# A change to a kernel

A Trainium2 kernel in raw Bass. Each change is traced through the code before it is run; then its result is given, and at the end why.

## The inputs

From the reference program:

~~~python
kernel_name = 'mk_recurrent_d1_jaxref_r4_5c8bf4'
~~~

The reference program's inputs, by name, type and shape:

~~~text
L0_attn_x: float32 [8, 512, 256]
L0_attn_W1q: float32 [256, 256]
L0_attn_b1q: float32 [256]
L0_attn_W2q: float32 [256, 256]
L0_attn_b2q: float32 [256]
L0_attn_W1k: float32 [256, 256]
L0_attn_b1k: float32 [256]
L0_attn_W2k: float32 [256, 256]
L0_attn_b2k: float32 [256]
L0_attn_W1v: float32 [256, 256]
L0_attn_b1v: float32 [256]
L0_attn_W2v: float32 [256, 256]
L0_attn_b2v: float32 [256]
L0_attn_ln_w: float32 [256]
L0_attn_ln_b: float32 [256]
L0_ffn_W1: float32 [1024, 256]
L0_ffn_b1: float32 [1024]
L0_ffn_W2: float32 [256, 1024]
L0_ffn_b2: float32 [256]
~~~

## The kernel

This version passes the check below. Parts that the changes do not touch are left out, as marked.

~~~python
import concourse.bass as bass
from concourse import mybir
from contextlib import ExitStack
FP32 = mybir.dt.float32
FP32R = mybir.dt.float32r
ALU = mybir.AluOpType
ACT = mybir.ActivationFunctionType
P = 128
B, T, C = 8, 512, 256
F = 4 * C
TT = T // P
CK = C // P
FT = F // P
EPS = 1e-5
INV_SCALE = 1.0 / float((C * T) ** 0.5)
FULL = (("hi", "hi"), ("lo", "hi"), ("hi", "lo"))
AT_L1, AT_F1, AT_K, AT_V, AT_D, AT_Y0, AT_S, AT_Y1, AT_O = 0, 6, 14, 16, 18, 19, 20, 24, 28
FILLS, BANKS = 32, 8
AT_NONE = (26, 27)
AT_X0 = 2
S_COLS = [T - j * P for j in range(TT)]
S_AT = [sum(S_COLS[:j]) for j in range(TT)]
COL_B1, COL_B2, COL_F1 = 0, 6, 10
ROW_B2V, ROW_F2, ROW_LNW, ROW_LNB = range(4)
WARM_UP = 9
def gated_block(nc, x, x_t, x_norm_rows, w_qkv, w1t, w2t, cols, rows, out):
    ctx = ExitStack()
    with ctx:
        def sb(name, shape, dt=FP32):
            return ctx.enter_context(nc.sbuf_tensor(name, shape, dt))
        def sem(name):
            return ctx.enter_context(nc.semaphore(name))
        ident = sb("ident", [P, P])
        ones = sb("ones", [P, P])
        ones_r = sb("ones_r", [P, P], FP32R)
        causal = sb("causal", [P, P])
        neg_half = sb("neg_half", [P, TT])
# ... lines 38 to 43 left out
        w1q = sb("w1q", [P, CK, F], FP32R)
        w2q = sb("w2q", [P, FT, C], FP32R)
        abs_sum = sb("abs_sum", [P, 2])
        thr = sb("thr", [P, 2])
        neg_thr = sb("neg_thr", [P, 2])
        x_all = sb("x_all", [P, B, TT, C])
        xn = sb("xn", [P, TT, C])
        y = sb("y", [P, TT, C])
        gw = sb("gw", [P, TT, C])
        v32 = sb("v32", [P, TT, C])
        v = {"hi": sb("v_hi", [P, TT, C], FP32R), "lo": sb("v_lo", [P, TT, C], FP32R)}
        x_stats = sb("x_stats", [P, TT, 6])
        x_part = sb("x_part", [P, 4, TT])
        x_norm = sb("x_norm", [P, 2, TT])
        x_mean, x_rstd = x_norm[:, 0], x_norm[:, 1]
        x_var = sb("x_var", [P, TT])
# ... lines 60 to 75 left out
        s32 = sb("s32", [P, sum(S_COLS)])
        s = {"hi": sb("s_hi", [P, sum(S_COLS)], FP32R), "lo": sb("s_lo", [P, sum(S_COLS)], FP32R)}
        bank = [ctx.enter_context(nc.psum_tensor(f"bank{n}", [P, T], FP32)) for n in range(BANKS)]
        GAMMA = (bank[4][:, 0:1], bank[5][:, 0:1])
        FOLD_Z, FOLD_DW, FOLD_D = bank[7][:, 0:CK], bank[7][:, CK:2 * CK], bank[7][:, 2 * CK:2 * CK + 1]
        RAW1, RAW2 = B - 4, B - 2
        raw1 = x_all[:, RAW1:RAW1 + 2].rearrange("p a t c -> p (a t c)")
        raw2 = x_all[:, RAW2:RAW2 + 2].rearrange("p a t c -> p (a t c)")
        flags = s32[:, 0:F]
        abs_out = r["lo"][:, 0:4].rearrange("p a t -> p (a t)")
        x0_loaded = [sem(f"x0_loaded{h}") for h in range(2)]
        x_loaded, cols_loaded, rows_loaded = sem("x_loaded"), sem("cols_loaded"), sem("rows_loaded")
        qkv_loaded = [sem(f"qkv_loaded{n}") for n in range(6)]
        raw1_loaded, raw2_loaded = sem("raw1_loaded"), sem("raw2_loaded")
        ident_zero, consts_made, causal_filled = sem("ident_zero"), sem("consts_made"), sem("causal_filled")
        ones_rounded = sem("ones_rounded")
        w_hi_made, w_split, w2v_hi_made, w2v_split = (
            sem("w_hi_made"), sem("w_split"), sem("w2v_hi_made"), sem("w2v_split"))
        folded, fold_hi_made, fold_read = sem("folded"), sem("fold_hi_made"), sem("fold_read")
        abs_summed, gamma_summed, thr_made = sem("abs_summed"), sem("gamma_summed"), sem("thr_made")
        flags_made, w1_quantized, w2_quantized = sem("flags_made"), sem("w1_quantized"), sem("w2_quantized")
        x_stats_made, x_var_made, x_rstd_made, xn_made = (
            sem("x_stats_made"), sem("x_var_made"), sem("x_rstd_made"), sem("xn_made"))
        xT_summed, l1_summed, f1_summed, z_summed, d_summed, v_summed, y_summed, s_summed, o_summed = (
            sem(n) for n in ("xT_summed", "l1_summed", "f1_summed", "z_summed", "d_summed", "v_summed", "y_summed",
                             "s_summed", "o_summed"))
        l1_whole, f1_whole = sem("l1_whole"), sem("f1_whole")
        d_read, v_read, y_read, s_read, o_read = (
            sem(n) for n in ("d_read", "v_read", "y_read", "s_read", "o_read"))
        xT_loaded, x_norm_stored, x_norm_loaded = sem("xT_loaded"), sem("x_norm_stored"), sem("x_norm_loaded")
        xT_centred, xT_normalised = sem("xT_centred"), sem("xT_normalised")
        xT_hi_made, xT_split = sem("xT_hi_made"), sem("xT_split")
        g_split, r_split = sem("g_split"), sem("r_split")
# ... lines 109 to 116 left out
        STAGES = ((AT_L1, 6, g_split, 6, 0), (AT_F1, FT, r_split, FT, 0), (AT_K, 2, z_split, 2, 0),
# ... lines 118 to 120 left out
        def reading_of(at):
            if at in AT_NONE:
                at -= BANKS
            for first, fills, read, per_batch, before in STAGES:
                if first <= at < first + fills:
                    return read, per_batch, before + at - first + 1
        block = ctx.enter_context(nc.Block())
        @block.sync
        def _(sp):
            def load_x(b):
                sp.dma_start(x_all[:, b], x[b].rearrange("(t p) c -> p t c", p=P)).then_inc(x_loaded, 16)
            def load_square(n):
                sp.dma_start(raw_qkv[:, n], w_qkv[n].rearrange("(k p) c -> p k c", p=P)).then_inc(qkv_loaded[n], 16)
            sp.dma_start(x_all[:, 0, 0:2], x[0, 0:2 * P].rearrange("(t p) c -> p t c", p=P)).then_inc(x0_loaded[0], 16)
            load_square(3)
            load_square(4)
            load_square(0)
            load_square(1)
            sp.dma_start(raw1.rearrange("p (k f) -> p k f", k=CK),
                         w1t.rearrange("(k p) f -> p k f", p=P)).then_inc(raw1_loaded, 16)
            load_square(2)
            sp.dma_start(raw2.rearrange("p (f c) -> p f c", f=FT),
                         w2t.rearrange("(f p) c -> p f c", p=P)).then_inc(raw2_loaded, 16)
            load_square(5)
            for b in range(1, RAW1):
                if b > 1:
                    sp.wait_ge(x_loaded, 16 * b - 16)
                load_x(b)
            def load_xT(b):
                sp.dma_start(xT32, x_t[b].rearrange("(k p) t -> p k t", p=P)).then_inc(xT_loaded, 16)
            def spread_x_norm(b):
                sp.wait_ge(x_rstd_made, b + 1)
                sp.dma_start(x_norm_rows[b], x_norm[:]).then_inc(x_norm_stored, 16)
                sp.wait_ge(x_norm_stored, 16 * b)
                sp.dma_start(x_norm_all, x_norm_rows[b].rearrange("(o p) n t -> o (p n t)", o=1).broadcast_to((P, 2 * T))
                             ).then_inc(x_norm_loaded, 16)
            load_xT(1)
            sp.wait_ge(xT_summed, CK)
            spread_x_norm(1)
            sp.wait_ge(w1_quantized, 2)
            sp.wait_ge(w2_quantized, 2)
            with sp.Fori(RAW1, B) as b:
                sp.wait_ge(x_loaded, 16 * b - 16)
                load_x(b)
            def store(b, t, tiles, ready):
                sp.wait_ge(out_made, ready)
                sp.dma_start(out[b, t * P:(t + tiles) * P].rearrange("(t p) c -> p t c", p=P),
                             x_all[:, b, t:t + tiles]).then_inc(stored, 16)
            with sp.Fori(1, B - 1) as i:
                sp.wait_ge(gb_made, 2 * i)
                load_xT(i + 1)
                store(i - 1, 0, 2, 2 * i - 1)
                store(i - 1, 2, 2, 2 * i)
                spread_x_norm(i + 1)
            store(B - 2, 0, 2, 2 * B - 3)
            store(B - 2, 2, 2, 2 * B - 2)
            store(B - 1, 0, 2, 2 * B - 1)
            store(B - 1, 2, 1, 2 * B)
            store(B - 1, 3, 1, 2 * B + 1)
            sp.wait_ge(stored, 16 * (2 * B + 1))
        @block.gpsimd
        def _(pool):
            nc.gpsimd.memset(ident[:], 0.0).then_inc(ident_zero, 1)
            nc.gpsimd.memset(neg_half[:], -0.5).then_inc(consts_made, 1)
            pool.wait_ge(ident_zero, 1)
            nc.gpsimd.affine_select(out=ident[:], in_=ident[:], compare_op=ALU.not_equal, fill=1.0, base=0,
                                    pattern=[[-1, P]], channel_multiplier=1).then_inc(consts_made, 1)
            nc.gpsimd.memset(ones[:], 1.0).then_inc(consts_made, 1)
            nc.gpsimd.memset(causal[:], INV_SCALE).then_inc(causal_filled, 1)
            pool.wait_ge(causal_filled, 1)
            nc.gpsimd.affine_select(out=causal[:], in_=causal[:], compare_op=ALU.is_ge, fill=0.0, base=0,
                                    pattern=[[1, P]], channel_multiplier=-1).then_inc(consts_made, 1)
            def x_rstd_of(b):
                pool.wait_ge(x_var_made, b + 1)
                nc.gpsimd.tensor_tensor(x_rstd, x_var[:], neg_half[:], ALU.pow).then_inc(x_rstd_made, 1)
            pool.wait_ge(consts_made, 4)
            x_rstd_of(0)
            pool.wait_ge(qkv_loaded[5], 16)
            nc.gpsimd.tensor_copy(w["hi"][:, 4], raw_qkv[:, 5]).then_inc(w2v_hi_made, 1)
            pool.wait_ge(w2v_hi_made, 1)
            nc.gpsimd.tensor_tensor(w["lo"][:, 4], raw_qkv[:, 5], w["hi"][:, 4].bitcast(FP32),
                                    ALU.subtract).then_inc(w2v_split, 1)
            def xT_normalise(b):
                pool.wait_ge(xT_loaded, 16 * b)
                pool.wait_ge(x_norm_loaded, 16 * b)
                for k in range(CK):
                    half = xT32[:, k].rearrange("q (t p) -> q t p", t=TT)
                    nc.gpsimd.tensor_tensor(half, half, x_mean_all, ALU.subtract).then_inc(xT_centred, 1)
                    pool.wait_ge(xT_centred, CK * (b - 1) + k + 1)
                    nc.gpsimd.tensor_tensor(half, half, x_rstd_all, ALU.mult).then_inc(xT_normalised, 1)
            def batch(i, last=False):
                if not last:
                    x_rstd_of(i + 1)
                    xT_normalise(i + 1)
                pool.wait_ge(v_hi_made, i + 1)
                nc.gpsimd.tensor_tensor(v["lo"][:], v32[:], v["hi"][:].bitcast(FP32),
                                        ALU.subtract).then_inc(v_split, 1)
                def offset(t, tiles, n, gate):
                    part = slice(t, t + tiles)
                    pool.wait_ge(*gate)
                    nc.gpsimd.tensor_tensor(y[:, part], y[:, part], row[:, ROW_LNB:ROW_LNB + 1].broadcast_to((P, tiles, C)),
                                            ALU.mult).then_inc(gb_part, 1)
                    pool.wait_ge(gb_part, 2 * i + n)
                    nc.gpsimd.tensor_tensor(x_all[:, i, part], x_all[:, i, part], y[:, part],
                                            ALU.add).then_inc(gb_made, 1)
                def o_rstd_of(h):
                    half = slice(2 * h, 2 * h + 2)
                    pool.wait_ge(o_var_made, 2 * i + h + 1)
                    nc.gpsimd.tensor_tensor(o_rstd[:, half], o_var[:, half], neg_half[:, half],
                                            ALU.pow).then_inc(o_rstd_made, 1)
                if last:
                    pool.wait_ge(silu_made, 2 * i + 1)
                    nc.gpsimd.tensor_tensor(gw[:, 0:2], y[:, 0:2], row[:, ROW_LNW:ROW_LNW + 1].broadcast_to((P, 2, C)),
                                            ALU.mult).then_inc(last_gw_made, 1)
                    offset(0, 2, 1, (last_gw_made, 1))
                    offset(2, 1, 2, (gw_made, 2 * i + 1))
                    o_rstd_of(0)
                    offset(3, 1, 3, (gw_made, 2 * i + 2))
                else:
                    offset(0, 2, 1, (gw_made, 2 * i + 1))
                    offset(2, 2, 2, (gw_made, 2 * i + 2))
                    o_rstd_of(0)
                o_rstd_of(1)
            pool.wait_ge(rows_loaded, 16)
            batch(0)
            with pool.Fori(1, B - 1) as i:
                batch(i)
            batch(B - 1, last=True)
        @block.scalar
        def _(act):
            act.dma_start(x_all[:, 0, 2:4], x[0, 2 * P:T].rearrange("(t p) c -> p t c", p=P)).then_inc(x0_loaded[1], 16)
            act.dma_start(col[:], cols).then_inc(cols_loaded, 16)
            def weight_hi(n, raw):
                act.wait_ge(qkv_loaded[raw], 16)
                nc.scalar.copy(w["hi"][:, n], raw_qkv[:, raw]).then_inc(w_hi_made, 1)
            def abs_sum_of(n, raw, loaded):
                act.wait_ge(loaded, 16)
                if n:
                    act.wait_ge(abs_summed, n)
                nc.scalar.activation(abs_out, raw, ACT.Abs, accum_out=abs_sum[:, n:n + 1]).then_inc(abs_summed, 1)
            def xT_hi(b):
                act.wait_ge(f1_summed, 8 * b)
                for k in range(CK):
                    act.wait_ge(xT_normalised, CK * (b - 1) + k + 1)
                    nc.scalar.copy(xT["hi"][:, k], xT32[:, k]).then_inc(xT_hi_made, 1)
            weight_hi(0, 0)
            weight_hi(1, 1)
            act.dma_start(row[:], rows.rearrange("(o r) c -> o r c", o=1).broadcast_to((P, 4, C))).then_inc(rows_loaded, 16)
            for k in range(CK):
                act.wait_ge(xT_summed, k + 1)
                nc.scalar.copy(xT["hi"][:, k], bank[AT_X0 + k][:]).then_inc(xT_hi_made, 1)
            act.wait_ge(folded, 1)
            nc.scalar.copy(w["hi"][:, 3].rearrange("p k c -> p (k c)"), bank[6][:]).then_inc(fold_hi_made, 1)
            abs_sum_of(0, raw1, raw1_loaded)
            weight_hi(2, 2)
            act.wait_ge(cols_loaded, 16)
            def batch(i, first=False, last=False):
                for m in range(6):
                    act.wait_ge(l1_summed, 6 * i + m + 1)
                    b1 = col[:, COL_B1 + m:COL_B1 + m + 1]
                    pre = bank[(AT_L1 + m) % BANKS]
                    nc.scalar.activation(g["hi"][:, m], pre[:], ACT.Gelu, bias=b1)
                    nc.scalar.activation(pre[:], pre[:], ACT.Gelu, bias=b1).then_inc(l1_whole, 1)
                    if first and m == 2:
                        abs_sum_of(1, raw2, raw2_loaded)
                for f in range(FT):
                    act.wait_ge(f1_summed, 8 * i + f + 1)
                    if first and f == 0:
                        act.wait_ge(abs_summed, 2)
                    b1 = col[:, COL_F1 + f:COL_F1 + f + 1]
                    pre = bank[(AT_F1 + f) % BANKS]
                    nc.scalar.activation(r["hi"][:, f], pre[:], ACT.Relu, bias=b1)
                    nc.scalar.activation(pre[:], pre[:], ACT.Relu, bias=b1).then_inc(f1_whole, 1)
                if first:
                    act.wait_ge(fold_read, 1)
                for k in range(CK):
                    act.wait_ge(z_summed, 2 * i + k + 1)
                    nc.scalar.activation(z["hi"][:, k], bank[(AT_K + k) % BANKS][:], ACT.Identity,
                                         bias=z_bias[:, k:k + 1]).then_inc(z_hi_made, 1)
                if not last:
                    xT_hi(i + 1)
                act.wait_ge(v_read, 2 * i + 2)
                nc.scalar.copy(v["hi"][:], v32[:]).then_inc(v_hi_made, 1)
                def silu(t, tiles, ready):
                    act.wait_ge(y_read, ready)
                    nc.scalar.activation(y[:, t:t + tiles], y[:, t:t + tiles], ACT.Silu).then_inc(silu_made, 1)
                silu(0, 2, 3 * i + 1)
                for j in range(TT):
                    act.wait_ge(s_read, 4 * i + j + 1)
                    at = slice(S_AT[j], S_AT[j] + S_COLS[j])
                    nc.scalar.copy(s["hi"][:, at], s32[:, at]).then_inc(s_hi_made, 1)
                if not last:
                    silu(2, 2, 3 * i + 3)
                else:
                    silu(2, 1, 3 * i + 2)
                    silu(3, 1, 3 * i + 3)
# ... lines 317 to 321 left out
        def _(dve):
            STEPS = TT + 5
            HALF_STEPS = 2 + 5
            def aggregate(stats, part, mean, var, steps, ready, made, tiles=slice(0, TT)):
                even_mean, even_sq, odd_mean, odd_sq = (stats[:, tiles, n] for n in (1, 2, 4, 5))
                part, mean, var = part[:, :, tiles], mean[:, tiles], var[:, tiles]
                dve.wait_ge(steps, ready)
                nc.vector.tensor_tensor(part[:, 0], even_mean, odd_mean, ALU.add).then_inc(steps, 1)
                nc.vector.tensor_tensor(part[:, 1], even_mean, odd_mean, ALU.subtract).then_inc(steps, 1)
                nc.vector.scalar_tensor_tensor(part[:, 2], even_sq, C * EPS, odd_sq, ALU.add, ALU.add).then_inc(steps, 1)
                dve.wait_ge(steps, ready + 3)
                nc.vector.tensor_scalar(mean, part[:, 0], 0.5, None, ALU.mult).then_inc(steps, 1)
                nc.vector.scalar_tensor_tensor(part[:, 3], part[:, 1], 0.25, part[:, 1], ALU.mult, ALU.mult).then_inc(steps, 1)
                dve.wait_ge(steps, ready + 5)
                nc.vector.scalar_tensor_tensor(var, part[:, 2], 1.0 / C, part[:, 3], ALU.mult, ALU.add).then_inc(made, 1)
            def x_statistics(b, first=False, second=False):
                if not first:
                    dve.wait_ge(x_loaded, 16 * b)
                    if not second:
                        dve.wait_ge(x_norm_stored, 16 * b - 16)
                for t in range(TT):
                    if first and t % 2 == 0:
                        dve.wait_ge(x0_loaded[t // 2], 16)
                    nc.vector.bn_stats(x_stats[:, t], x_all[:, b, t]).then_inc(x_stats_made, 1)
                aggregate(x_stats, x_part, x_mean, x_var, x_stats_made, STEPS * b + TT, x_var_made)
            def x_normalise0():
                dve.wait_ge(x_rstd_made, 1)
                for t in range(TT):
                    nc.vector.tensor_scalar(xn[:, t], x_all[:, 0, t], x_mean[:, t:t + 1], x_rstd[:, t:t + 1],
                                            ALU.subtract, ALU.mult).then_inc(xn_made, 1)
            def xT_lo(b, src):
                for k in range(CK):
                    dve.wait_ge(xT_hi_made, 2 * b + k + 1)
                    nc.vector.tensor_tensor(xT["lo"][:, k], src[k], xT["hi"][:, k].bitcast(FP32),
                                            ALU.subtract).then_inc(xT_split, 1)
            x_statistics(0, first=True)
            x_normalise0()
            def split_weight(n):
                dve.wait_ge(w_hi_made, n + 1)
                nc.vector.tensor_tensor(w["lo"][:, n], raw_qkv[:, n], w["hi"][:, n].bitcast(FP32),
                                        ALU.subtract).then_inc(w_split, 1)
            split_weight(0)
            split_weight(1)
            xT_lo(0, [bank[AT_X0 + k][:] for k in range(CK)])
            dve.wait_ge(consts_made, 4)
            nc.vector.tensor_copy(ones_r[:], ones[:]).then_inc(ones_rounded, 1)
            def thresholds(n, total):
                dve.wait_ge(gamma_summed, n + 1)
                nc.vector.tensor_scalar(thr[:, n:n + 1], total, 0.5 / (C * F), 0.5 * EPS,
                                        ALU.mult, ALU.add).then_inc(thr_made, 1)
                nc.vector.tensor_scalar(neg_thr[:, n:n + 1], total, -0.5 / (C * F), -0.5 * EPS,
                                        ALU.mult, ALU.add).then_inc(thr_made, 1)
            def quantise(n, raw, quant, done):
                dve.wait_ge(thr_made, 2 * n + 2)
                for h in range(2):
                    part = slice(h * F, (h + 1) * F)
                    if n or h:
                        dve.wait_ge(done if h else w1_quantized, 1 if h else 2)
                    nc.vector.tensor_scalar(flags, raw[:, part], neg_thr[:, n:n + 1], None,
                                            ALU.is_lt).then_inc(flags_made, 1)
                    dve.wait_ge(flags_made, 2 * n + h + 1)
                    nc.vector.scalar_tensor_tensor(quant[:, part], raw[:, part], thr[:, n:n + 1], flags,
                                                   ALU.is_gt, ALU.subtract).then_inc(done, 1)
            dve.wait_ge(fold_hi_made, 1)
            nc.vector.tensor_tensor(w["lo"][:, 3].rearrange("p k c -> p (k c)"), bank[6][:],
                                    w["hi"][:, 3].rearrange("p k c -> p (k c)").bitcast(FP32),
                                    ALU.subtract).then_inc(fold_read, 1)
            split_weight(2)
            thresholds(0, GAMMA[0])
            quantise(0, raw1, w1q[:].rearrange("p a b -> p (a b)"), w1_quantized)
            dve.wait_ge(folded, 2)
            nc.vector.tensor_copy(z_bias[:], FOLD_Z)
            nc.vector.tensor_copy(d_const[:], FOLD_D)
            nc.vector.tensor_copy(d_weight[:], FOLD_DW).then_inc(fold_read, 1)
            dve.wait_ge(rows_loaded, 16)
            dve.wait_ge(cols_loaded, 16)
            def batch(i, first=False, last=False):
                if not (first or last):
                    x_statistics(i + 1)
                def g_lo(m):
                    dve.wait_ge(l1_whole, 6 * i + m + 1)
                    nc.vector.tensor_tensor(g["lo"][:, m], bank[(AT_L1 + m) % BANKS][:], g["hi"][:, m].bitcast(FP32),
                                            ALU.subtract).then_inc(g_split, 1)
                g_lo(0)
                g_lo(1)
# ... lines 407 to 409 left out
                nc.vector.tensor_scalar(e32[:], bank[(AT_L1 + 2) % BANKS][:], d_weight[:, 0:1], None,
                                        ALU.mult).then_inc(e_half, 1)
                g_lo(2)
                dve.wait_ge(l1_whole, 6 * i + 4)
                dve.wait_ge(e_half, i + 1)
                nc.vector.scalar_tensor_tensor(e32[:], bank[(AT_L1 + 3) % BANKS][:], d_weight[:, 1:2], e32[:],
                                               ALU.mult, ALU.add).then_inc(e_made, 1)
                g_lo(3)
                g_lo(4)
                g_lo(5)
                if first:
                    x_statistics(1, second=True)
                dve.wait_ge(e_made, i + 1)
                nc.vector.tensor_copy(e["hi"][:], e32[:]).then_inc(e_hi_made, 1)
                dve.wait_ge(e_hi_made, i + 1)
                nc.vector.tensor_tensor(e["lo"][:], e32[:], e["hi"][:].bitcast(FP32), ALU.subtract).then_inc(e_split, 1)
                if first:
                    thresholds(1, GAMMA[1])
                    quantise(1, raw2, w2q[:].rearrange("p a b -> p (a b)"), w2_quantized)
                for f in range(FT):
                    dve.wait_ge(f1_whole, 8 * i + f + 1)
                    nc.vector.tensor_tensor(r["lo"][:, f], bank[(AT_F1 + f) % BANKS][:], r["hi"][:, f].bitcast(FP32),
                                            ALU.subtract).then_inc(r_split, 1)
                for k in range(CK):
                    dve.wait_ge(z_hi_made, 2 * i + k + 1)
                    nc.vector.scalar_tensor_tensor(z["lo"][:, k], bank[(AT_K + k) % BANKS][:], z_bias[:, k:k + 1],
                                                   z["hi"][:, k].bitcast(FP32), ALU.add, ALU.subtract).then_inc(z_split, 1)
                for n in range(2):
                    dve.wait_ge(v_summed, 2 * i + n + 1)
# ... lines 439 to 448 left out
                def gate(t, tiles, n):
                    part = slice(t, t + tiles)
                    dve.wait_ge(silu_made, 2 * i + n)
                    nc.vector.tensor_tensor(gw[:, part], y[:, part], row[:, ROW_LNW:ROW_LNW + 1].broadcast_to((P, tiles, C)),
                                            ALU.mult).then_inc(gw_made, 1)
# ... lines 454 to 473 left out
                def s_lo(j):
                    dve.wait_ge(s_hi_made, 4 * i + j + 1)
                    at = slice(S_AT[j], S_AT[j] + S_COLS[j])
                    nc.vector.tensor_tensor(s["lo"][:, at], s32[:, at], s["hi"][:, at].bitcast(FP32),
                                            ALU.subtract).then_inc(s_split, 1)
# ... lines 479 to 486 left out
                def bn_stats(t):
                    dve.wait_ge(o_summed, 4 * i + t + 1)
                    nc.vector.bn_stats(o_stats[:, t], bank[(AT_O + t) % BANKS][:, 0:C]).then_inc(o_stats_made, 1)
                def centre(tiles):
                    for t in tiles:
                        nc.vector.scalar_tensor_tensor(gw[:, t], bank[(AT_O + t) % BANKS][:, 0:C], o_mean[:, t:t + 1],
                                                       gw[:, t], ALU.subtract, ALU.mult).then_inc(o_read, 1)
# ... lines 494 to 501 left out
                def statistics(h):
                    for t in (2 * h, 2 * h + 1):
                        bn_stats(t)
                    aggregate(o_stats, o_part, o_mean, o_var, o_stats_made, HALF_STEPS * (2 * i + h) + 2,
                              o_var_made, slice(2 * h, 2 * h + 2))
# ... lines 507 to 533 left out
        def _(pe):
            def claim(i, at, first=False):
                read, per_batch, count = reading_of((at - BANKS) % FILLS)
                if at >= BANKS:
                    pe.wait_ge(read, per_batch * i + count)
                elif not first:
                    pe.wait_ge(read, per_batch * (i - 1) + count)
                return bank[at % BANKS]
            def transpose_x0():
                for t in range(TT):
                    pe.wait_ge(xn_made, t + 1)
                    for k in range(CK):
                        last = nc.tensor.transpose(bank[AT_X0 + k][:, t * P:(t + 1) * P],
                                                   xn[:, t, k * P:(k + 1) * P], ident[:])
                        if t == TT - 1:
                            last.then_inc(xT_summed, 1)
            pe.wait_ge(consts_made, 4)
            for _ in range(WARM_UP):
                nc.tensor.matmul(bank[7][:, 0:P], ones[:], ident[:], start=True, stop=True)
            def split_product(dst, pairs, before_low=None):
                for n, (a, b) in enumerate(pairs):
                    if before_low and n == len(pairs) - CK:
                        pe.wait_ge(*before_low)
                    last = nc.tensor.matmul(dst, a, b, start=(n == 0), stop=(n == len(pairs) - 1))
                return last
            w2qT, w2kT = raw_qkv[:, 3], raw_qkv[:, 4]
            b2q, b2k = col[:, COL_B2:COL_B2 + CK], col[:, COL_B2 + CK:COL_B2 + 2 * CK]
            def fold_weights():
                for n in (3, 4):
                    pe.wait_ge(qkv_loaded[n], 16)
                for n in range(CK):
                    last = split_product(bank[6][:, n * C:(n + 1) * C],
                                         [(w2kT[:, k, n * P:(n + 1) * P], w2qT[:, k]) for k in range(CK)])
                last.then_inc(folded, 1)
            def fold_biases():
                pe.wait_ge(cols_loaded, 16)
                for n in range(CK):
                    split_product(FOLD_DW[:, n:n + 1], [(w2kT[:, k, n * P:(n + 1) * P], b2q[:, k:k + 1])
                                                        for k in range(CK)])
                    split_product(FOLD_Z[:, n:n + 1], [(w2qT[:, k, n * P:(n + 1) * P], b2k[:, k:k + 1])
                                                       for k in range(CK)])
                split_product(FOLD_D, [(b2q[:, k:k + 1].broadcast_to((P, P)), b2k[:, k:k + 1])
                                       for k in range(CK)]).then_inc(folded, 1)
            def sum_partitions(n):
                pe.wait_ge(abs_summed, n + 1)
                nc.tensor.matmul(GAMMA[n], ones[:], abs_sum[:, n:n + 1], start=True, stop=True).then_inc(gamma_summed, 1)
            def ffn_out(i, at, tiles):
                dst = claim(i, at)
                for n, t in enumerate(tiles):
                    last = split_product(dst[:, n * C:(n + 1) * C],
                                         [(r[part][:, f, t * P:(t + 1) * P], w2q[:, f])
                                          for part in ("lo", "hi") for f in range(FT)])
                last.then_inc(y_summed, 1)
            def batch(i, first=False):
                pe.wait_ge(xT_hi_made, 2 * i + 2)
                for m in range(6):
                    if first:
                        pe.wait_ge(w_split, m // 2 + 1)
                    dst = claim(i, AT_L1 + m, first)
                    h = slice((m % 2) * P, (m % 2 + 1) * P)
                    split_product(dst[:], [(w[a][:, m // 2, k, h], xT[b][:, k])
                                           for a, b in FULL for k in range(CK)],
                                  (xT_split, 2 * i + 2) if m == 0 else None).then_inc(l1_summed, 1)
                    if first and m == 1:
                        sum_partitions(0)
                    if first and m == 3:
                        pe.wait_ge(thr_made, 2)
                if first:
                    pe.wait_ge(fold_read, 2)
                    pe.wait_ge(w1_quantized, 2)
                for f in range(FT):
                    if first and f == 4:
                        pe.wait_ge(g_split, 6)
                        sum_partitions(1)
                    if first and f == 7:
                        pe.wait_ge(thr_made, 4)
                    dst = claim(i, AT_F1 + f, first)
                    split_product(dst[:], [(w1q[:, k, f * P:(f + 1) * P], xT[part][:, k])
                                           for part in ("lo", "hi") for k in range(CK)]).then_inc(f1_summed, 1)
                pe.wait_ge(g_split, 6 * i + 4)
                for n in range(CK):
                    dst = claim(i, AT_K + n)
                    h = slice(n * P, (n + 1) * P)
                    split_product(dst[:], [(w[a][:, 3, k, h], g[b][:, 2 + k])
                                           for a, b in FULL for k in range(CK)]).then_inc(z_summed, 1)
                pe.wait_ge(g_split, 6 * i + 6)
                if first:
                    pe.wait_ge(w2v_split, 1)
                for n in range(2):
                    dst = claim(i, AT_V + n)
                    for t in (2 * n, 2 * n + 1):
                        done = split_product(dst[:, (t % 2) * C:(t % 2 + 1) * C],
                                             [(g[a][:, 4 + k, t * P:(t + 1) * P], w[b][:, 4, k])
                                              for a, b in FULL for k in range(CK)])
                    done.then_inc(v_summed, 1)
                if first:
                    pe.wait_ge(ones_rounded, 1)
                pe.wait_ge(e_split, i + 1)
                split_product(claim(i, AT_D)[:], [(ones_r[:], e[part][:]) for part in ("lo", "hi")]).then_inc(d_summed, 1)
                pe.wait_ge(r_split, 8 * i + 8)
                if first:
                    pe.wait_ge(w2_quantized, 2)
                ffn_out(i, AT_Y0, (0, 1))
                pe.wait_ge(z_split, 2 * i + 2)
                for j in range(TT):
                    dst = claim(i, AT_S + j)
# ... lines 640 to 642 left out
                ffn_out(i, AT_Y1 + 1, (3,))
                pe.wait_ge(v_split, i + 1)
                for t in range(TT):
                    pe.wait_ge(s_split, 4 * i + t + 1)
                    dst = claim(i, AT_O + t)
                    split_product(dst[:, 0:C], [(s[a][:, S_AT[j] + (t - j) * P:S_AT[j] + (t - j + 1) * P], v[b][:, j])
                                                for a, b in FULL for j in range(t + 1)]).then_inc(o_summed, 1)
            fold_weights()
            transpose_x0()
            fold_biases()
            batch(0, first=True)
            with pe.Fori(1, B) as i:
                batch(i)
def kernel(**inputs):
# ... lines 657 to 659 left out
    def by_partition(name):
        return np.asarray(inputs[name]).reshape(-1, P).T
# ... lines 662 to 675 left out
    aps = {n: nc.dram_tensor(f"in_{n}", a.shape, FP32, kind="ExternalInput").ap() for n, a in arrays.items()}
    out = nc.dram_tensor("out", (B, T, C), FP32, kind="ExternalOutput").ap()
    x_norm_rows = nc.dram_tensor("x_norm_rows", (B, P, 2, TT), FP32, kind="Internal").ap()
# ... lines 679 to 683 left out
~~~

## The check

Each version is built for the chip and then run in the instruction-level simulator with its race detector on. The run must end, and the outputs must be finite and agree with the reference within bounds. A version can fail by a data race, a semaphore race, a deadlock, NaN or inf, wrong values, a read of memory that it has not written, or a refusal by the build. The simulator fills memory that was never written with NaN and refuses most reads of bytes that still belong to an earlier tile. The race detector takes semaphore waits and drains, with what follows from them, as order. Queue order serves between TensorE's matmuls and transposes, except in the row-tile case below; on another engine it does not order a compute instruction's write after an earlier compute instruction's read, whatever the distance. It also counts as data races, when nothing orders them, two engines on one PSUM bank and 32-partition quadrant, reads included; two matmuls from different row tiles of one tiling mode into one bank and quadrant; and two Pool instructions in which different Q7 cores both read or both write the same 16 partitions, the cores being counted from each operand's start partition. A wait on an engine's compute instruction covers its earlier compute instructions. Most reads of SBUF or PSUM bytes last written under another tensor's name are refused, padding included.

## Change 1, to the kernel above

~~~diff
--- before.py
+++ after.py
@@ -76,14 +76,15 @@
         s32 = sb("s32", [P, sum(S_COLS)])
         s = {"hi": sb("s_hi", [P, sum(S_COLS)], FP32R), "lo": sb("s_lo", [P, sum(S_COLS)], FP32R)}
         bank = [ctx.enter_context(nc.psum_tensor(f"bank{n}", [P, T], FP32)) for n in range(BANKS)]
-        GAMMA = (bank[4][:, 0:1], bank[5][:, 0:1])
+        GAMMA = (bank[7][:, 8:9], bank[7][:, 9:10])
         FOLD_Z, FOLD_DW, FOLD_D = bank[7][:, 0:CK], bank[7][:, CK:2 * CK], bank[7][:, 2 * CK:2 * CK + 1]
         RAW1, RAW2 = B - 4, B - 2
-        raw1 = x_all[:, RAW1:RAW1 + 2].rearrange("p a t c -> p (a t c)")
-        raw2 = x_all[:, RAW2:RAW2 + 2].rearrange("p a t c -> p (a t c)")
+        raw1 = x_all[:, RAW1:RAW1 + 2].rearrange("p a t c -> p (a t c)").rearrange("p (k f) -> p k f", k=CK)
+        raw2 = x_all[:, RAW2:RAW2 + 2].rearrange("p a t c -> p (a t c)").rearrange("p (f c) -> p f c", f=FT)
         flags = s32[:, 0:F]
+        less = gw[:].rearrange("p t c -> p (t c)").rearrange("p (f c) -> p f c", c=C)
         abs_out = r["lo"][:, 0:4].rearrange("p a t -> p (a t)")
-        x0_loaded = [sem(f"x0_loaded{h}") for h in range(2)]
+        x0_loaded = [sem(f"x0_loaded{t}") for t in range(TT)]
         x_loaded, cols_loaded, rows_loaded = sem("x_loaded"), sem("cols_loaded"), sem("rows_loaded")
         qkv_loaded = [sem(f"qkv_loaded{n}") for n in range(6)]
         raw1_loaded, raw2_loaded = sem("raw1_loaded"), sem("raw2_loaded")
@@ -94,8 +95,11 @@
         folded, fold_hi_made, fold_read = sem("folded"), sem("fold_hi_made"), sem("fold_read")
         abs_summed, gamma_summed, thr_made = sem("abs_summed"), sem("gamma_summed"), sem("thr_made")
         flags_made, w1_quantized, w2_quantized = sem("flags_made"), sem("w1_quantized"), sem("w2_quantized")
+        less_made, more_made, w2_rest_quantized = sem("less_made"), sem("more_made"), sem("w2_rest_quantized")
         x_stats_made, x_var_made, x_rstd_made, xn_made = (
             sem("x_stats_made"), sem("x_var_made"), sem("x_rstd_made"), sem("xn_made"))
+        x0_stats_made, x0_var_made, x0_rstd_made = (
+            [sem(f"{n}{h}") for h in range(2)] for n in ("x0_stats_made", "x0_var_made", "x0_rstd_made"))
         xT_summed, l1_summed, f1_summed, z_summed, d_summed, v_summed, y_summed, s_summed, o_summed = (
             sem(n) for n in ("xT_summed", "l1_summed", "f1_summed", "z_summed", "d_summed", "v_summed", "y_summed",
                              "s_summed", "o_summed"))
@@ -131,15 +135,16 @@
                 sp.dma_start(x_all[:, b], x[b].rearrange("(t p) c -> p t c", p=P)).then_inc(x_loaded, 16)
             def load_square(n):
                 sp.dma_start(raw_qkv[:, n], w_qkv[n].rearrange("(k p) c -> p k c", p=P)).then_inc(qkv_loaded[n], 16)
-            sp.dma_start(x_all[:, 0, 0:2], x[0, 0:2 * P].rearrange("(t p) c -> p t c", p=P)).then_inc(x0_loaded[0], 16)
+            sp.dma_start(x_all[:, 0, 0], x[0, 0:P]).then_inc(x0_loaded[0], 16)
+            sp.dma_start(x_all[:, 0, 2], x[0, 2 * P:3 * P]).then_inc(x0_loaded[2], 16)
             load_square(3)
             load_square(4)
             load_square(0)
             load_square(1)
-            sp.dma_start(raw1.rearrange("p (k f) -> p k f", k=CK),
+            sp.dma_start(raw1,
                          w1t.rearrange("(k p) f -> p k f", p=P)).then_inc(raw1_loaded, 16)
             load_square(2)
-            sp.dma_start(raw2.rearrange("p (f c) -> p f c", f=FT),
+            sp.dma_start(raw2,
                          w2t.rearrange("(f p) c -> p f c", p=P)).then_inc(raw2_loaded, 16)
             load_square(5)
             for b in range(1, RAW1):
@@ -149,7 +154,7 @@
             def load_xT(b):
                 sp.dma_start(xT32, x_t[b].rearrange("(k p) t -> p k t", p=P)).then_inc(xT_loaded, 16)
             def spread_x_norm(b):
-                sp.wait_ge(x_rstd_made, b + 1)
+                sp.wait_ge(x_rstd_made, b)
                 sp.dma_start(x_norm_rows[b], x_norm[:]).then_inc(x_norm_stored, 16)
                 sp.wait_ge(x_norm_stored, 16 * b)
                 sp.dma_start(x_norm_all, x_norm_rows[b].rearrange("(o p) n t -> o (p n t)", o=1).broadcast_to((P, 2 * T))
@@ -158,7 +163,8 @@
             sp.wait_ge(xT_summed, CK)
             spread_x_norm(1)
             sp.wait_ge(w1_quantized, 2)
-            sp.wait_ge(w2_quantized, 2)
+            sp.wait_ge(w2_quantized, 1)
+            sp.wait_ge(w2_rest_quantized, 1)
             with sp.Fori(RAW1, B) as b:
                 sp.wait_ge(x_loaded, 16 * b - 16)
                 load_x(b)
@@ -191,15 +197,29 @@
             nc.gpsimd.affine_select(out=causal[:], in_=causal[:], compare_op=ALU.is_ge, fill=0.0, base=0,
                                     pattern=[[1, P]], channel_multiplier=-1).then_inc(consts_made, 1)
             def x_rstd_of(b):
-                pool.wait_ge(x_var_made, b + 1)
+                pool.wait_ge(x_var_made, b)
                 nc.gpsimd.tensor_tensor(x_rstd, x_var[:], neg_half[:], ALU.pow).then_inc(x_rstd_made, 1)
             pool.wait_ge(consts_made, 4)
-            x_rstd_of(0)
+            for h in range(2):
+                half = slice(2 * h, 2 * h + 2)
+                pool.wait_ge(x0_var_made[h], 1)
+                nc.gpsimd.tensor_tensor(x_rstd[:, half], x_var[:, half], neg_half[:, half],
+                                        ALU.pow).then_inc(x0_rstd_made[h], 1)
             pool.wait_ge(qkv_loaded[5], 16)
             nc.gpsimd.tensor_copy(w["hi"][:, 4], raw_qkv[:, 5]).then_inc(w2v_hi_made, 1)
             pool.wait_ge(w2v_hi_made, 1)
             nc.gpsimd.tensor_tensor(w["lo"][:, 4], raw_qkv[:, 5], w["hi"][:, 4].bitcast(FP32),
                                     ALU.subtract).then_inc(w2v_split, 1)
+            def quantise_rest():
+                rest = slice(FT // 2, FT)
+                pool.wait_ge(thr_made, 4)
+                nc.gpsimd.tensor_scalar(less, raw2[:, rest], neg_thr[:, 1:2], None, ALU.is_lt).then_inc(less_made, 1)
+                nc.gpsimd.tensor_scalar(w2q[:, rest], raw2[:, rest], thr[:, 1:2], None, ALU.is_gt).then_inc(more_made, 1)
+                pool.wait_ge(less_made, 1)
+                pool.wait_ge(more_made, 1)
+                nc.gpsimd.tensor_tensor(w2q[:, rest], w2q[:, rest].bitcast(FP32), less,
+                                        ALU.subtract).then_inc(w2_rest_quantized, 1)
+            quantise_rest()
             def xT_normalise(b):
                 pool.wait_ge(xT_loaded, 16 * b)
                 pool.wait_ge(x_norm_loaded, 16 * b)
@@ -248,7 +268,8 @@
             batch(B - 1, last=True)
         @block.scalar
         def _(act):
-            act.dma_start(x_all[:, 0, 2:4], x[0, 2 * P:T].rearrange("(t p) c -> p t c", p=P)).then_inc(x0_loaded[1], 16)
+            act.dma_start(x_all[:, 0, 1], x[0, P:2 * P]).then_inc(x0_loaded[1], 16)
+            act.dma_start(x_all[:, 0, 3], x[0, 3 * P:T]).then_inc(x0_loaded[3], 16)
             act.dma_start(col[:], cols).then_inc(cols_loaded, 16)
             def weight_hi(n, raw):
                 act.wait_ge(qkv_loaded[raw], 16)
@@ -257,18 +278,18 @@
                 act.wait_ge(loaded, 16)
                 if n:
                     act.wait_ge(abs_summed, n)
-                nc.scalar.activation(abs_out, raw, ACT.Abs, accum_out=abs_sum[:, n:n + 1]).then_inc(abs_summed, 1)
+                nc.scalar.activation(abs_out, raw.rearrange("p a b -> p (a b)"), ACT.Abs, accum_out=abs_sum[:, n:n + 1]).then_inc(abs_summed, 1)
             def xT_hi(b):
                 act.wait_ge(f1_summed, 8 * b)
                 for k in range(CK):
                     act.wait_ge(xT_normalised, CK * (b - 1) + k + 1)
                     nc.scalar.copy(xT["hi"][:, k], xT32[:, k]).then_inc(xT_hi_made, 1)
             weight_hi(0, 0)
-            weight_hi(1, 1)
             act.dma_start(row[:], rows.rearrange("(o r) c -> o r c", o=1).broadcast_to((P, 4, C))).then_inc(rows_loaded, 16)
             for k in range(CK):
                 act.wait_ge(xT_summed, k + 1)
                 nc.scalar.copy(xT["hi"][:, k], bank[AT_X0 + k][:]).then_inc(xT_hi_made, 1)
+            weight_hi(1, 1)
             act.wait_ge(folded, 1)
             nc.scalar.copy(w["hi"][:, 3].rearrange("p k c -> p (k c)"), bank[6][:]).then_inc(fold_hi_made, 1)
             abs_sum_of(0, raw1, raw1_loaded)
@@ -281,7 +302,7 @@
                     pre = bank[(AT_L1 + m) % BANKS]
                     nc.scalar.activation(g["hi"][:, m], pre[:], ACT.Gelu, bias=b1)
                     nc.scalar.activation(pre[:], pre[:], ACT.Gelu, bias=b1).then_inc(l1_whole, 1)
-                    if first and m == 2:
+                    if first and m == 1:
                         abs_sum_of(1, raw2, raw2_loaded)
                 for f in range(FT):
                     act.wait_ge(f1_summed, 8 * i + f + 1)
@@ -334,65 +355,71 @@
                 nc.vector.scalar_tensor_tensor(part[:, 3], part[:, 1], 0.25, part[:, 1], ALU.mult, ALU.mult).then_inc(steps, 1)
                 dve.wait_ge(steps, ready + 5)
                 nc.vector.scalar_tensor_tensor(var, part[:, 2], 1.0 / C, part[:, 3], ALU.mult, ALU.add).then_inc(made, 1)
-            def x_statistics(b, first=False, second=False):
-                if not first:
-                    dve.wait_ge(x_loaded, 16 * b)
-                    if not second:
-                        dve.wait_ge(x_norm_stored, 16 * b - 16)
+            def x_statistics(b, second=False):
+                dve.wait_ge(x_loaded, 16 * b)
+                if not second:
+                    dve.wait_ge(x_norm_stored, 16 * b - 16)
                 for t in range(TT):
-                    if first and t % 2 == 0:
-                        dve.wait_ge(x0_loaded[t // 2], 16)
                     nc.vector.bn_stats(x_stats[:, t], x_all[:, b, t]).then_inc(x_stats_made, 1)
-                aggregate(x_stats, x_part, x_mean, x_var, x_stats_made, STEPS * b + TT, x_var_made)
+                aggregate(x_stats, x_part, x_mean, x_var, x_stats_made, STEPS * (b - 1) + TT, x_var_made)
+            def x_statistics0():
+                for h in range(2):
+                    for t in (2 * h, 2 * h + 1):
+                        dve.wait_ge(x0_loaded[t], 16)
+                        nc.vector.bn_stats(x_stats[:, t], x_all[:, 0, t]).then_inc(x0_stats_made[h], 1)
+                    aggregate(x_stats, x_part, x_mean, x_var, x0_stats_made[h], 2, x0_var_made[h],
+                              slice(2 * h, 2 * h + 2))
             def x_normalise0():
-                dve.wait_ge(x_rstd_made, 1)
-                for t in range(TT):
-                    nc.vector.tensor_scalar(xn[:, t], x_all[:, 0, t], x_mean[:, t:t + 1], x_rstd[:, t:t + 1],
-                                            ALU.subtract, ALU.mult).then_inc(xn_made, 1)
+                for h in range(2):
+                    dve.wait_ge(x0_rstd_made[h], 1)
+                    for t in (2 * h, 2 * h + 1):
+                        nc.vector.tensor_scalar(xn[:, t], x_all[:, 0, t], x_mean[:, t:t + 1], x_rstd[:, t:t + 1],
+                                                ALU.subtract, ALU.mult).then_inc(xn_made, 1)
             def xT_lo(b, src):
                 for k in range(CK):
                     dve.wait_ge(xT_hi_made, 2 * b + k + 1)
                     nc.vector.tensor_tensor(xT["lo"][:, k], src[k], xT["hi"][:, k].bitcast(FP32),
                                             ALU.subtract).then_inc(xT_split, 1)
-            x_statistics(0, first=True)
-            x_normalise0()
             def split_weight(n):
                 dve.wait_ge(w_hi_made, n + 1)
                 nc.vector.tensor_tensor(w["lo"][:, n], raw_qkv[:, n], w["hi"][:, n].bitcast(FP32),
                                         ALU.subtract).then_inc(w_split, 1)
+            x_statistics0()
+            x_normalise0()
             split_weight(0)
+            xT_lo(0, [bank[AT_X0 + k][:] for k in range(CK)])
             split_weight(1)
-            xT_lo(0, [bank[AT_X0 + k][:] for k in range(CK)])
-            dve.wait_ge(consts_made, 4)
-            nc.vector.tensor_copy(ones_r[:], ones[:]).then_inc(ones_rounded, 1)
             def thresholds(n, total):
                 dve.wait_ge(gamma_summed, n + 1)
                 nc.vector.tensor_scalar(thr[:, n:n + 1], total, 0.5 / (C * F), 0.5 * EPS,
                                         ALU.mult, ALU.add).then_inc(thr_made, 1)
                 nc.vector.tensor_scalar(neg_thr[:, n:n + 1], total, -0.5 / (C * F), -0.5 * EPS,
                                         ALU.mult, ALU.add).then_inc(thr_made, 1)
-            def quantise(n, raw, quant, done):
-                dve.wait_ge(thr_made, 2 * n + 2)
-                for h in range(2):
-                    part = slice(h * F, (h + 1) * F)
-                    if n or h:
-                        dve.wait_ge(done if h else w1_quantized, 1 if h else 2)
-                    nc.vector.tensor_scalar(flags, raw[:, part], neg_thr[:, n:n + 1], None,
-                                            ALU.is_lt).then_inc(flags_made, 1)
-                    dve.wait_ge(flags_made, 2 * n + h + 1)
-                    nc.vector.scalar_tensor_tensor(quant[:, part], raw[:, part], thr[:, n:n + 1], flags,
-                                                   ALU.is_gt, ALU.subtract).then_inc(done, 1)
+            def quantise(raw, quant, n, scratch, done):
+                nc.vector.tensor_scalar(scratch, raw, neg_thr[:, n:n + 1], None, ALU.is_lt).then_inc(flags_made, 1)
+                dve.wait_ge(flags_made, done[1])
+                nc.vector.scalar_tensor_tensor(quant, raw, thr[:, n:n + 1], scratch,
+                                               ALU.is_gt, ALU.subtract).then_inc(done[0], 1)
             dve.wait_ge(fold_hi_made, 1)
             nc.vector.tensor_tensor(w["lo"][:, 3].rearrange("p k c -> p (k c)"), bank[6][:],
                                     w["hi"][:, 3].rearrange("p k c -> p (k c)").bitcast(FP32),
                                     ALU.subtract).then_inc(fold_read, 1)
             split_weight(2)
-            thresholds(0, GAMMA[0])
-            quantise(0, raw1, w1q[:].rearrange("p a b -> p (a b)"), w1_quantized)
+            dve.wait_ge(consts_made, 4)
+            nc.vector.tensor_copy(ones_r[:], ones[:]).then_inc(ones_rounded, 1)
             dve.wait_ge(folded, 2)
             nc.vector.tensor_copy(z_bias[:], FOLD_Z)
             nc.vector.tensor_copy(d_const[:], FOLD_D)
             nc.vector.tensor_copy(d_weight[:], FOLD_DW).then_inc(fold_read, 1)
+            thresholds(0, GAMMA[0])
+            dve.wait_ge(thr_made, 2)
+            for h in range(2):
+                if h:
+                    dve.wait_ge(w1_quantized, 1)
+                part = slice(h * (F // 2), (h + 1) * (F // 2))
+                quantise(raw1[:, :, part], w1q[:, :, part], 0, flags.rearrange("p (k f) -> p k f", k=CK), (w1_quantized, h + 1))
+            x_statistics(1, second=True)
+            thresholds(1, GAMMA[1])
             dve.wait_ge(rows_loaded, 16)
             dve.wait_ge(cols_loaded, 16)
             def batch(i, first=False, last=False):
@@ -417,16 +444,16 @@
                 g_lo(3)
                 g_lo(4)
                 g_lo(5)
-                if first:
-                    x_statistics(1, second=True)
                 dve.wait_ge(e_made, i + 1)
                 nc.vector.tensor_copy(e["hi"][:], e32[:]).then_inc(e_hi_made, 1)
                 dve.wait_ge(e_hi_made, i + 1)
                 nc.vector.tensor_tensor(e["lo"][:], e32[:], e["hi"][:].bitcast(FP32), ALU.subtract).then_inc(e_split, 1)
-                if first:
-                    thresholds(1, GAMMA[1])
-                    quantise(1, raw2, w2q[:].rearrange("p a b -> p (a b)"), w2_quantized)
                 for f in range(FT):
+                    if first and f == 2:
+                        dve.wait_ge(thr_made, 4)
+                        dve.wait_ge(w1_quantized, 2)
+                        quantise(raw2[:, 0:FT // 2], w2q[:, 0:FT // 2], 1, flags.rearrange("p (f c) -> p f c", c=C),
+                                 (w2_quantized, 3))
                     dve.wait_ge(f1_whole, 8 * i + f + 1)
                     nc.vector.tensor_tensor(r["lo"][:, f], bank[(AT_F1 + f) % BANKS][:], r["hi"][:, f].bitcast(FP32),
                                             ALU.subtract).then_inc(r_split, 1)
@@ -539,8 +566,8 @@
                 elif not first:
                     pe.wait_ge(read, per_batch * (i - 1) + count)
                 return bank[at % BANKS]
-            def transpose_x0():
-                for t in range(TT):
+            def transpose_x0(tiles):
+                for t in tiles:
                     pe.wait_ge(xn_made, t + 1)
                     for k in range(CK):
                         last = nc.tensor.transpose(bank[AT_X0 + k][:, t * P:(t + 1) * P],
@@ -558,13 +585,9 @@
                 return last
             w2qT, w2kT = raw_qkv[:, 3], raw_qkv[:, 4]
             b2q, b2k = col[:, COL_B2:COL_B2 + CK], col[:, COL_B2 + CK:COL_B2 + 2 * CK]
-            def fold_weights():
-                for n in (3, 4):
-                    pe.wait_ge(qkv_loaded[n], 16)
-                for n in range(CK):
-                    last = split_product(bank[6][:, n * C:(n + 1) * C],
-                                         [(w2kT[:, k, n * P:(n + 1) * P], w2qT[:, k]) for k in range(CK)])
-                last.then_inc(folded, 1)
+            def fold_weights(n):
+                return split_product(bank[6][:, n * C:(n + 1) * C],
+                                     [(w2kT[:, k, n * P:(n + 1) * P], w2qT[:, k]) for k in range(CK)])
             def fold_biases():
                 pe.wait_ge(cols_loaded, 16)
                 for n in range(CK):
@@ -595,17 +618,17 @@
                                            for a, b in FULL for k in range(CK)],
                                   (xT_split, 2 * i + 2) if m == 0 else None).then_inc(l1_summed, 1)
                     if first and m == 1:
+                        fold_biases()
+                    if first and m == 3:
                         sum_partitions(0)
-                    if first and m == 3:
-                        pe.wait_ge(thr_made, 2)
-                if first:
-                    pe.wait_ge(fold_read, 2)
-                    pe.wait_ge(w1_quantized, 2)
                 for f in range(FT):
-                    if first and f == 4:
-                        pe.wait_ge(g_split, 6)
+                    if first and f % (FT // 2) == 0:
+                        pe.wait_ge(w1_quantized, 2 * f // FT + 1)
+                    if first and f == 0:
+                        pe.wait_ge(fold_read, 1)
+                    if first and f == 1:
                         sum_partitions(1)
-                    if first and f == 7:
+                        pe.wait_ge(fold_read, 2)
                         pe.wait_ge(thr_made, 4)
                     dst = claim(i, AT_F1 + f, first)
                     split_product(dst[:], [(w1q[:, k, f * P:(f + 1) * P], xT[part][:, k])
@@ -632,7 +655,8 @@
                 split_product(claim(i, AT_D)[:], [(ones_r[:], e[part][:]) for part in ("lo", "hi")]).then_inc(d_summed, 1)
                 pe.wait_ge(r_split, 8 * i + 8)
                 if first:
-                    pe.wait_ge(w2_quantized, 2)
+                    pe.wait_ge(w2_quantized, 1)
+                    pe.wait_ge(w2_rest_quantized, 1)
                 ffn_out(i, AT_Y0, (0, 1))
                 pe.wait_ge(z_split, 2 * i + 2)
                 for j in range(TT):
@@ -647,9 +671,12 @@
                     dst = claim(i, AT_O + t)
                     split_product(dst[:, 0:C], [(s[a][:, S_AT[j] + (t - j) * P:S_AT[j] + (t - j + 1) * P], v[b][:, j])
                                                 for a, b in FULL for j in range(t + 1)]).then_inc(o_summed, 1)
-            fold_weights()
-            transpose_x0()
-            fold_biases()
+            for n in (3, 4):
+                pe.wait_ge(qkv_loaded[n], 16)
+            fold_weights(0)
+            transpose_x0((0, 1))
+            fold_weights(1).then_inc(folded, 1)
+            transpose_x0((2, 3))
             batch(0, first=True)
             with pe.Fori(1, B) as i:
                 batch(i)
~~~

### Trace

1. The hunks in order.
- `GAMMA` moves from banks 4 and 5 to `bank[7]` columns 8 and 9; `raw1`, `raw2` become 3-D views; new `less` over `gw`; `x0_loaded` has four semaphores.
- New semaphores `less_made`, `more_made`, `w2_rest_quantized`, `x0_stats_made/x0_var_made/x0_rstd_made[h]`.
- SP: x0 tiles 0, 2 loaded singly; `spread_x_norm` waits `x_rstd_made >= b`; reloads from `RAW1` wait `w2_quantized 1`, `w2_rest_quantized 1`.
- Pool: `x_rstd_of` waits `x_var_made >= b`; batch-0 rstd in halves; `quantise_rest()` before `batch(0)` writes `less`, `w2q[:, 4:8]`.
- ACT: x0 tiles 1, 3; `weight_hi(1, 1)` after the xT copies; `abs_sum_of(1)` at m == 1.
- DVE: `x_statistics0`, halved `x_normalise0`, new `quantise`; `thresholds(0)` after the fold reads; `x_statistics(1)` and `thresholds(1)` moved before `batch`; w2 half quantised at f == 2.
- PE: `fold_biases` at m == 1, `sum_partitions(0)` at m == 3, `sum_partitions(1)` at f == 1; new waits in the F1 loop; prologue interleaves `fold_weights` and `transpose_x0`.

2. Partly left out are, among others, `batch`, `finish`, `kernel`, `s_scale`, `y_bias` and three rows of `STAGES`; nothing below rests on them.

3. Renumbered counts. Batch 0 no longer increments `x_stats_made`, `x_var_made`, `x_rstd_made`. For b = 1, `aggregate` waits `9*0 + 4 = 4` after four `bn_stats`, then 7, then 9; b = 2 waits 13; b = 7 waits 58. `x_var_made` reaches b after batch b, `x_rstd_of(b)` waits b, `spread_x_norm(b)` waits b. In `x_statistics0`, each `x0_stats_made[h]` gets 2, then waits 2, 5, 7. These agree with the increments.

4. Prologue progress. DVE: statistics, Pool rstd halves, `xn_made` 1..4. PE: `fold_weights(0)`, tiles 0, 1, `fold_weights(1)` (`folded` 1), tiles 2, 3 (`xT_summed` 2). ACT: `weight_hi(0,0)`, xT copies (`xT_hi_made` 2), `weight_hi(1,1)`, bank 6 copy, `abs_sum_of(0)`, `weight_hi(2,2)`. DVE: `split_weight(0)`, `xT_lo(0)`, `split_weight(1)`, fold lo (`fold_read` 1), `split_weight(2)`. Does `xT_lo` reading bank 2 meet ACT or PE there? It waits `xT_hi_made >= k+1`, which follows `xT_summed >= k+1`. PE overwrites bank 2 at m = 2 after `xT_split >= 2` at m = 0. Both are ordered.

5. PE L1 loop, i = 0, `first`. `claim(0, m, True)` with `at < BANKS` waits on nothing. m = 0, 1 need `w_split` 1. `fold_biases()` gives `folded` 2. m = 2, 3 need `w_split` 2. `sum_partitions(0)` waits `abs_summed >= 1` and writes `bank[7][:, 8:9]`. m = 4, 5 need `w_split` 3. All are reachable, so `l1_summed` gets to 6.

6. Bank 7: is the `GAMMA[0]` matmul ordered against DVE's reads of `FOLD_Z`, `FOLD_D`, `FOLD_DW`? DVE: `dve.wait_ge(folded, 2)`, three `tensor_copy` from bank 7, the last `.then_inc(fold_read, 1)`. PE between `fold_biases()` and `sum_partitions(0)` waits only `w_split >= 2` and `abs_summed >= 1`. `split_weight(1)` precedes the fold copies on DVE, and `abs_sum_of(0)` waits on nothing from DVE's copies. In the other direction DVE waits `gamma_summed >= 1` only in `thresholds(0)`, after the copies. `fold_read >= 2` appears on PE only at f == 1. The Trainium skill, "PSUM — Partial Sum Buffer", states that two engines on one bank and quadrant collide even at disjoint columns, and warns to guard by bank rather than address. Both accesses span all 128 partitions. The matmul and the three copies are unordered: a bank conflict on every schedule, since no wait links them.

7. Does execution get to both accesses? `fold_biases` needs `cols_loaded`, `xT_hi_made` 2, `w_split` 1, `xT_split` 2, all met in step 4. DVE's `wait_ge(folded, 2)` follows `split_weight(2)`, which needs `w_hi_made` 3, given by ACT after `raw1_loaded` and `qkv_loaded[2]`. PE's `abs_summed >= 1` comes from the same ACT prologue. No cycle stands in front; both sides run during L1 of batch 0.

8. Continuing past it. `thresholds(0)` waits `gamma_summed` 1, `thr_made` becomes 2, quantise h = 0 and 1 use `flags_made` 1, 2 and give `w1_quantized` 2; h = 1 waits `w1_quantized` 1 before rewriting `flags`. Shapes: `raw1[:, :, part]` is [P, 2, 512], `flags` viewed with k = 2 is [P, 2, 512]. `x_statistics(1)` overwrites `x_mean`, `x_var`; the chain `xn_made` → `xT_summed` → `xT_hi_made`, waited in `xT_lo`, orders that after the batch-0 reads. Then `thresholds(1)` waits `gamma_summed >= 2` before any `g_lo`.

9. Can `gamma_summed` reach 2 without `g_split`? f = 0: waits `w1_quantized` 1, `fold_read` 1, then `claim(0, 6, True)`: 6 < 8, no wait, bank 6, last read by the fold lo, covered by `fold_read` 1. f = 1: `sum_partitions(1)` waits `abs_summed >= 2`. ACT runs `abs_sum_of(1)` after m = 1, needing `l1_summed` 2, `raw2_loaded`, `abs_summed` 1. It is met, so `gamma_summed` 2 arrives, `thr_made` 4, and PE proceeds. f = 2 claims `at` 8, reading `g_split` 1, which DVE then supplies. No deadlock forms here.

10. Second bank 7 write. `sum_partitions(1)` stands before `pe.wait_ge(fold_read, 2)`. Is it ordered after DVE's bank 7 reads? `w1_quantized >= 1` at f = 0 comes from a DVE instruction later than the fold copies and `thresholds(0)`, and a wait on an engine's compute instruction covers its earlier compute instructions. The f = 1 product then overwrites bank 7 after `thr_made >= 4`, covering `thresholds(1)`. f = 4 waits `2*4//8 + 1 = 2`. These close.

11. Pool `quantise_rest`. Operands are all SBUF; `less` is [P, 4, 256], matching `raw2[:, 4:8]`. It waits `thr_made` 4, which follows `abs_summed` 2 and so `raw2_loaded`. The subtract waits `less_made` and `more_made`. `less` is a view of `gw`, so the name is unchanged. The printed DVE `gate` write to `gw` waits `silu_made`, which follows `y_read`; PE waits `w2_rest_quantized` before `ffn_out`, but the `y_read` producer is not printed. On comparison ops or a float32r output for a GpSimd `tensor_scalar` the Trainium skill does not say, so a build refusal remains an open risk that the printed lines cannot settle.

12. DVE quantise at f == 2 waits `thr_made` 4 and `w1_quantized` 2 before rewriting `flags`, then `flags_made` 3; `w2_quantized` reaches 1, matching SP and PE. SP's reload of `x_all[:, 4:8]` also needs ACT's reads of `raw2` done: `thr_made` 4 carries `abs_summed` 2 into both quantise steps. The removed `pe.wait_ge(g_split, 6)` and `thr_made 2` guarded banks 4 and 5, which `GAMMA` has left.

13. Weighing. The counts agree and no cycle was found. The certain fault is step 6: the `GAMMA[0]` matmul into bank 7 has no wait linking it to the DVE fold copies from bank 7. A refusal of the new Pool instructions would come earlier but is only possible. The forecast is a data race, a PSUM bank conflict on bank 7 in batch 0.

Verdict before the run: it fails with a data race (chance of passing: 4 in 100).

### Result

The version failed with a data race.

~~~text
PsumBankConflict: PSUM bank conflict (core 0): DVE READ(bank7) and the earlier PE WRITE(bank7) both use PSUM bank 7, partitions 0-31, and nothing orders them: the earlier instruction is PE instruction #56 and engine DVE is only synchronized with PE instructions through #43.
Prior Instruction I-1271 :  PE Matmult wait:S[abs_summed]>=1 out=[dt.float32@bank7_set+8:[[512, 128], [1, 1]]] in=[dt.float32@abs_sum_set:[[2, 128], [1, 1]], dt.float32@ones_set:[[128, 128], [1, 128]]] start_tensor_calc=True stop_tensor_calc=True tile_size=(128, 128) tile_position=(0, 0)  update:S[gamma_summed]++1
Current Instruction I-622 : DVE TensorCopy wait:S[folded]>=2 out=[dt.float32@z_bias_set:[[2, 128], [1, 2]]] in=[dt.float32@bank7_set:[[512, 128], [1, 2]]] 
~~~

## Trying a fix

Step 6 found this: the PE write, instruction #56 at `bank7_set+8`, is `GAMMA[0]`; the DVE `TensorCopy` into `z_bias` reads `FOLD_Z`, synchronized only through #43. The moved `GAMMA` set it off. PE must wait for `fold_read` 2 before `sum_partitions(0)`, the first write after `fold_biases`.

~~~diff
--- before.py
+++ after.py
@@ -621,4 +621,5 @@
                         fold_biases()
                     if first and m == 3:
+                        pe.wait_ge(fold_read, 2)
                         sum_partitions(0)
                 for f in range(FT):
~~~

The wait puts all three fold copies before the `GAMMA[0]` matmul. No cycle forms: those copies need `folded` 2, given at m == 1, and ACT's `w_hi_made` 3, none of which needs `GAMMA[0]`. `sum_partitions(1)` already follows `thresholds(0)` through `w1_quantized` 1. The printed counts agree. The remaining risks are the Pool comparisons into `less` and `w2q`, and overlaps in left-out lines; passing is likely. Chance of passing: 82 in 100.

The patched version passed the check.

The run confirms that the added wait clears the conflict and that the Pool comparisons build; the patched version was not run on a chip. It cures the fault and keeps bank 7 for `GAMMA`, giving up any overlap of the fold copies with `sum_partitions(0)` and PE's later products. PE's later waits on `fold_read` 1 and 2 are redundant, as they already were behind the wait for `w1_quantized` 1 at f == 0. "the first write after `fold_biases`" holds for bank 7 only: m == 2 and 3 write banks 2 and 3. The moved `GAMMA` set this fault off only together with the move of `thresholds(0, GAMMA[0])`: before the change DVE waited for `gamma_summed` ahead of the fold copies, which would have put the `GAMMA[0]` matmul before them.

## Why change 1 failed

The deciding rule is in the check and in the Trainium skill, "PSUM — Partial Sum Buffer": two engines on one bank and quadrant collide even at disjoint columns. Before the change this matmul wrote bank 4, and bank 7 was rewritten only after `pe.wait_ge(fold_read, 2)`. A chip is exposed too: if the accesses overlap in time, that page gives `PSUM_COLLISION`, status 1004, and mostly wrong data for the reader.

The trace in hindsight. Steps 6 and 7 decided it, and both hold. The patched version's pass settles step 11's doubts for the check: the build accepts the Pool instructions of `quantise_rest`, and no race was reported on `less` against the later `gw` writes. Printed lines already give that order, which step 11 missed: ACT's `xT_hi(1)` waits on `xT_normalised`, raised on Pool after `quantise_rest()`, and precedes the `silu` whose `silu_made` DVE's `gate` waits on. Step 2 says that nothing rests on the left-out lines, yet step 11 left its `y_read` question to them. Step 10's closure of `sum_partitions(1)` agrees with the pass, though the wait at m == 3 now covers the fold copies, so the run tests only its order after `thresholds(0)`.

To carry over. When a matmul output is moved into spare columns of a PSUM bank that another engine reads or writes, list that engine's accesses to the same 32-partition quadrants of the bank and find an order by waits or drains, in one direction or the other, between the matmul and each of them. Disjoint columns of one bank and quadrant give no protection.
